# A change to a kernel

A Trainium2 kernel in Tile. Each change is traced through the code before it is run; then its result is given, and at the end why.

## The inputs

From the reference program:

~~~python
kernel_name = 'mk_perceiver_d1_seqx_r2_46bd22'
~~~

The reference program's inputs, by name, type and shape:

~~~text
x: float32 [16, 64, 2048]
ctx_4096: float32 [16, 1601, 2048]
L0_xattn_conv_w: float32 [1, 2, 7]
L0_xattn_bn_gamma: float32 [1]
L0_xattn_bn_beta: float32 [1]
L0_attn_wq: float32 [2048, 2048]
L0_attn_wk: float32 [2048, 512]
L0_attn_wv: float32 [2048, 512]
L0_attn_wo: float32 [2048, 2048]
L0_ffn_gate_w: float32 [8, 2048]
L0_ffn_base_w: float32 [2048, 2048]
L0_ffn_base_b: float32 [2048]
L0_ffn_lora_A: float32 [8, 16, 2048]
L0_ffn_lora_B: float32 [8, 2048, 16]
~~~

## The kernel

This version passes the check below. Parts that the changes do not touch are left out, as marked.

~~~python
from contextlib import ExitStack
import numpy as np
import concourse.bass as bass
import concourse.tile as tile
from concourse import mybir
from concourse._compat import with_exitstack
F32 = mybir.dt.float32
F32R = mybir.dt.float32r
BF16 = mybir.dt.bfloat16
U8 = mybir.dt.uint8
AF = mybir.ActivationFunctionType
ALU = mybir.AluOpType
AX = mybir.AxisListType
P = 128
B, S, D = 16, 64, 2048
T = B * S
NC = D // P
CTX = 1601
K_TOP = 38
# ... lines 20 to 22 left out
E, R = 8, 16
HALF = T // 2
HB = B // 2
CK = 4
REST = CTX - S
CUT = 53
# ... lines 29 to 34 stand in the diff
BIG = float(np.finfo(np.float32).max)
GONE = float(np.finfo(np.float32).min)
PAD = -3.0e38
C_ID, C_COS, C_SIN, C_MASK, C_ONE, C_SHIFT = 0, 128, 192, 256, 320, 321
N_SHIFT = 390
N_CONST = C_SHIFT + N_SHIFT
# ... lines 41 to 71 left out
def block_kernel(ctx: ExitStack, tc: tile.TileContext, xT, cT, cst, cw, gamma, beta,
# ... lines 73 to 75 left out
    const = ctx.enter_context(tc.tile_pool(name="const", bufs=1))
    big = ctx.enter_context(tc.tile_pool(name="big", bufs=1))
    psj = ctx.enter_context(tc.tile_pool(name="psj", bufs=4, space=PSUM))
    psa = ctx.enter_context(tc.tile_pool(name="psa", bufs=4, space=PSUM))
    dram = ctx.enter_context(tc.tile_pool(name="dram", bufs=1, space=bass.MemoryType.DRAM))
    def bank(name):
        return psa.tile([P, 512], F32, tag="psa", name=name)
    def jbank(name):
        return psj.tile([P, 512], F32, tag="psj", name=name)
    mean_w = const.tile([P, P], F32, name="mean_w")
    nc.vector.memset(mean_w, 1.0 / D)
    eps = const.tile([P, 1], F32, name="eps")
# ... lines 88 to 92 left out
    std0 = const.tile([P, T], F32, name="std0")
    rstds = const.tile([P, 2, HALF], F32, name="rstds")
    gate = const.tile([P, 2, NC, B], F32, name="gate")
    y_d = [dram.tile([NC, P, HALF], F32, name=f"y_d{h}") for h in range(2)]
    def crucial_any(ap, X, pooled):
        for b in range(B):
            h, b8 = divmod(b, HB)
            sel = ap.tile([P, NC, 72], F32, tag="sel", name=f"any_sel_{b}")
            for k in range(NC):
# ... lines 102 to 105 left out
                for r in range(4):
                    nc.vector.max(out=m8[:, r, :], in_=c)
                    nc.vector.match_replace(
                        out=c, in_to_replace=m8[:, r, :], in_values=c, imm_value=GONE)
                last = ap.tile([P, 72], F32, tag="last", name=f"any_last_{b}_{k}")
                nc.scalar.copy(last[:, :S], c[:, :S])
                nc.vector.max(out=last[:, S:], in_=c)
                nc.vector.match_replace(
                    out=sel[:, k, :], in_to_replace=last[:, S:], in_values=last, imm_value=GONE)
            mk = ap.tile([P, NC, S], U8, tag="mk", name=f"any_mk_{b}", bufs=1)
            nc.vector.tensor_scalar(mk, sel[:, :, :S], GONE, None, ALU.is_equal)
            nc.scalar.dma_start(out=m_rows(b), in_=mk)
            f = ap.tile([P, NC, S], F32, tag="f", name=f"any_f_{b}", bufs=1)
            for _ in pool_features(f, mk, X[h][:, :, b8 * S:(b8 + 1) * S], pooled[:, :, :, :, b]):
                pass
    def pool_features(f, mk, x, out):
        nc.vector.tensor_tensor(f, mk, x, ALU.mult)
        yield
        for side in range(2):
            for what, op in enumerate((ALU.max, ALU.add)):
# ... lines 126 to 132 stand in the diff
        quarter = cp.tile([P, P], BF16, name="quarter")
# ... lines 134 to 140 stand in the diff
            pm = bank(f"pm0_{h}")
            for k in range(NC):
                nc.tensor.matmul(pm, mean_w, X[h][:, k, :], start=(k == 0), stop=(k == NC - 1))
            nc.scalar.copy(mean0[:, cols], pm)
            yield
            pv = bank(f"pv0_{h}")
# ... lines 147 to 153 stand in the diff
            nc.scalar.activation(std0[:, cols], pv, AF.Sqrt, bias=eps)
            nc.vector.reciprocal(rstds[:, h, :], std0[:, cols])
            yield
            for k in range(NC):
                eng = nc.gpsimd if k % 2 else nc.vector
                eng.tensor_tensor(X[h][:, k, :], X[h][:, k, :], rstds[:, h, :], ALU.mult)
                yield
        def negated(dst, p, tmp, eng):
            eng.tensor_scalar(tmp, p, 0.0, 1.0 - BELOW, ALU.is_lt, ALU.mult)
            eng.tensor_scalar(tmp, tmp, -1.0, None, ALU.add)
# ... lines 164 to 177 stand in the diff
        def signs(out, c, bias, n=REST):
            nc.scalar.activation(junk[:, :n], c, AF.Sign, bias=bias, scale=BELOW, accum_out=out)
        def counts(out, cs, ps, nm):
            n = len(cs)
            y = cp.tile([P, 2, REST + 3], BF16, tag="cmp", name=f"cmp_{nm}", bufs=2)
            for i in range(n):
                nc.vector.tensor_scalar(y[:, i, :REST], cs[i], ps[i], None, ALU.is_gt)
            pc = bank(f"pc_{nm}")[:, :n * CUT].rearrange("p (i c) -> p i c", i=n)
            for j in range(REST // CUT):
# ... lines 187 to 198 stand in the diff
            d = small(g, f"d{nm}")
            nc.gpsimd.tensor_scalar(c, count, limit, None, ALU.is_le)
            nc.gpsimd.tensor_scalar(d, count, limit, None, ALU.is_gt)
            ca, db = small(g, f"ca{nm}", 2, n), small(g, f"db{nm}", 2, n)
            cb, db_ = (v.unsqueeze(2).unsqueeze(3).to_broadcast([P, G, 2, n]) for v in (c, d))
# ... lines 204 to 206 left out
            return ca
        def round1(g):
            b, k = divmod(g * G, NC)
# ... lines 210 to 224 stand in the diff
        def on_act(g):
            return g % (NC // G) != NC // G - 1
        def round3(g):
            b, k = divmod(g * G, NC)
            q = group.pop(g)
            cs, n3 = q["chosen"], batch[b]["n3"]
# ... lines 231 to 238 stand in the diff
            v = [cp.tile(shape[:2], F32, tag=f"pv{i}_{shape[1]}", name=f"pv{i}_{nm}", bufs=1)
                 for i in range(3)]
            eq, pr = (cp.tile(shape, F32, tag=f"pick{i}_{shape[1]}", name=f"pick{i}_{nm}", bufs=1)
                      for i in range(2))
            nc.vector.tensor_tensor(eq, icst[:, I_1:I_1 + n].unsqueeze(1).to_broadcast(shape),
                                    m.unsqueeze(2).to_broadcast(shape), ALU.is_equal)
            nc.vector.tensor_tensor(pr, eq, top, ALU.mult)
            nc.vector.tensor_reduce(v[0], pr, AX.X, ALU.add)
            nc.vector.tensor_scalar(v[2], m, 0.0, BIG, ALU.is_equal, ALU.mult)
            nc.vector.tensor_tensor(v[0], v[0], v[2], ALU.add)
            nc.vector.tensor_tensor(pr[:, :, 1:], eq[:, :, :n - 1], top[:, :, 1:], ALU.mult)
            nc.vector.tensor_reduce(v[1], pr[:, :, 1:], AX.X, ALU.add)
            return v[0], v[1]
        def end_batch(b):
            q = batch.pop(b)
            s1, s2, n3 = q["s1"], q["s2"], q["n3"]
            h, b8 = divmod(b, HB)
# ... lines 256 to 265 left out
            th, nxt = picked(m, q["top"][:, :, 0, :], 8, f"{b}")
# ... lines 267 to 271 left out
            yield
            mk = cp.tile([P, NC, S], U8, tag="mk", name=f"mk_{b}", bufs=2)
            nc.vector.tensor_tensor(mk, q["cand"], th.unsqueeze(2).to_broadcast([P, NC, S]),
                                    ALU.is_ge)
            nc.scalar.dma_start(out=m_rows(b), in_=mk)
            yield
            f = cp.tile([P, NC, S], F32, tag="f", name=f"f_{b}", bufs=1)
            yield from pool_features(f, mk, X[h][:, :, b8 * S:(b8 + 1) * S],
                                     pooled[:, :, :, :, b])
        def rest_of(b0, b1, J):
            nb = b1 - b0
            n, h = nb * NC, b0 // HB
            cols = slice(b0 * NC, b1 * NC)
            def t(shape, nm, dt=F32):
                return cp.tile(shape, dt, tag=f"r_{nm}", name=f"r_{nm}_{b0}", bufs=1)
            e8 = t([P, 8], "e8")
            nc.vector.max(out=e8, in_=enc[:, cols])
# ... lines 289 to 295 stand in the diff
                e = e8[:, j:j + 1]
                nc.vector.tensor_scalar(rowf[:, j, 0:1], e, -1.0, 0.0, ALU.add, ALU.max)
                nc.vector.tensor_scalar(rowf[:, j, 0:1], rowf[:, j, 0:1], float(P),
                                        icst[:, I_P:I_P + 1], ALU.mult, ALU.add)
            nc.vector.tensor_copy(row[:, :, 0], rowf[:, :, 0])
# ... lines 301 to 307 stand in the diff
            for j in range(J):
                ej = eq[:, j].rearrange("p b k -> p (b k)")
                nc.vector.tensor_scalar(ej, ids[:, cols], e8[:, j:j + 1], None, ALU.is_equal)
                nc.vector.tensor_tensor(tmp, ej, icst[:, I_ROW + b0 * NC:I_ROW + b1 * NC],
                                        ALU.mult)
                nc.vector.tensor_reduce(rowf[:, j, 1:2], tmp, AX.X, ALU.add)
# ... lines 314 to 316 left out
            eb = t([P, J, nb], "eb")
            nc.vector.tensor_reduce(eb, eq, AX.X, ALU.add)
            yield
            mine = t([P, nb, S], "wide")
            st = t([P, J, 2, S], "st")
            tc_ = slice(b0 * S, b1 * S)
            for j in range(J):
                for i, src in enumerate((mean0[:, tc_], rstds.rearrange("p h t -> p (h t)")[:, tc_])):
                    nc.vector.tensor_tensor(
                        mine, src.rearrange("p (b s) -> p b s", s=S),
                        eb[:, j].unsqueeze(2).to_broadcast([P, nb, S]), ALU.mult)
                    nc.vector.tensor_reduce(st[:, j, i], mine.rearrange("p b s -> p s b"), AX.X,
                                            ALU.add)
                yield
            nc.vector.tensor_tensor(xr, xr, st[:, :, 0], ALU.subtract)
            nc.vector.tensor_tensor(xr, xr, st[:, :, 1], ALU.mult)
# ... lines 333 to 341 stand in the diff
            na, nv = t([P, J], "na"), t([P, J], "nv")
            nc.vector.memset(w, 0.0)
            opts = top[:, :, :, :15]
            cut = S + ON_ACT
            for step in (8, 4, 2, 1):
                yield
# ... lines 348 to 355 stand in the diff
                nc.vector.tensor_scalar(cond, nv, K_TOP - step - ON_ACT / 2, None, ALU.is_le)
                nc.vector.scalar_tensor_tensor(w, cond, float(step), w, ALU.mult, ALU.add)
                if step > 1:
                    r = step - 1
                    nxt, alt = t([P, J, 2, r], f"opt{step}"), t([P, J, 2, r], f"alt{step}")
                    cb = cond.unsqueeze(2).unsqueeze(3).to_broadcast([P, J, 2, r])
                    nc.vector.tensor_tensor(nxt, opts[:, :, :, step:], cb, ALU.mult)
                    nc.vector.tensor_scalar(cond, cond, 0.0, None, ALU.is_equal)
                    nc.vector.tensor_tensor(alt, opts[:, :, :, :r], cb, ALU.mult)
                    nc.vector.tensor_tensor(nxt, nxt, alt, ALU.add)
# ... lines 366 to 374 stand in the diff
            yield
            f, vals = t([P, J, S], "f"), t([P, 2, 2, J], "vals")
            for _ in pool_features(f, mk, xr, vals):
                pass
            part = pooled[:, :, :, :, b0:b1].rearrange("p a s k b -> p (a s) b k")
            here = t([P, 4, nb, NC], "wide")
            for j in range(J):
                yield
                v4 = vals[:, :, :, j].rearrange("p a s -> p (a s)")
                nc.vector.tensor_tensor(
                    here.rearrange("p a b k -> p a (b k)"),
                    eq[:, j].rearrange("p b k -> p (b k)").unsqueeze(1).to_broadcast([P, 4, n]),
                    v4.unsqueeze(2).to_broadcast([P, 4, n]), ALU.mult)
                nc.vector.tensor_scalar(eq[:, j], eq[:, j], 0.0, None, ALU.is_equal)
                for a in range(4):
                    nc.vector.tensor_tensor(part[:, a], part[:, a], eq[:, j], ALU.mult)
                    nc.vector.tensor_tensor(part[:, a], part[:, a], here[:, a], ALU.add)
# ... lines 392 to 394 left out
            nc.vector.tensor_reduce(some, eb, AX.X, ALU.add)
            nc.vector.tensor_tensor(bad, bad, some, ALU.mult)
            for j in range(J):
                nc.vector.tensor_tensor(over, over, bad[:, j:j + 1], ALU.max)
        groups, per = B * NC // G, NC // G
        aside = []
        norms = {}
        def advance(gen, steps=1):
            for _ in range(steps):
                if next(gen, True) is True:
                    return True
            return False
        def pooling():
            for b in range(B):
                while b not in ended or norms[b // HB] is not None:
                    yield
                yield from end_batch(b)
# ... lines 412 to 448 stand in the diff
                if advance(gen):
                    aside.remove(gen)
    X = [big.tile([P, NC, HALF], F32, tag=f"half{h}", name=f"X{h}") for h in range(2)]
    m_d = dram.tile([B * P * NC + P, S], U8, name="m_d")
    def m_rows(b):
        return m_d[b * P * NC:(b + 1) * P * NC, :].rearrange("(p k) c -> p k c", k=NC)
    with tc.tile_pool(name="gate", bufs=1) as gp:
# ... lines 456 to 530 stand in the diff
    def split(hi, lo, src):
        nc.scalar.copy(hi, src)
        nc.vector.tensor_tensor(lo, src, hi.bitcast(F32), ALU.subtract)
    def weights(src, nm):
        raw = wp.tile([P, 512], F32, tag="raw", name=f"w_{nm}", bufs=4)
        nc.sync.dma_start(out=raw, in_=src)
        hi = wp.tile([P, 512], F32R, tag="hi", name=f"wh_{nm}")
        lo = wp.tile([P, 512], F32R, tag="lo", name=f"wl_{nm}")
        split(hi, lo, raw)
# ... lines 540 to 544 left out
    def operand(h, nm):
        return tuple(spool.tile([P, NC, HALF], F32R, tag=f"s{i}", name=f"s{i}_{nm}{h}")
                     for i in range(2))
    def project(wsrc, xs, nm, last=True):
        out = jbank(f"pp_{nm}")
        for c in range(NC // CK):
            hi, lo = weights(wsrc[:, c * 512:(c + 1) * 512], f"{nm}_{c}")
            for i in range(CK):
                k = c * CK + i
                cols = slice(i * P, (i + 1) * P)
# ... lines 555 to 603 stand in the diff
        nc.vector.tensor_tensor(t, mean, mean, ALU.mult)
        nc.vector.tensor_tensor(t, pv, t, ALU.subtract)
# ... lines 606 to 617 stand in the diff
    def split_heads(Q, xs):
        for k in range(NC):
            src = grouped(Q)[:, k // REPS, k % REPS // 2, :, k % 2, :]
            split(*(v[:, k, :].rearrange("p (b s) -> p b s", s=S) for v in xs), src)
    cosb, sinb = (csb[:, c:c + S].unsqueeze(1).to_broadcast([P, HB, S]) for c in (C_COS, C_SIN))
    maskb = csb[:, C_MASK:C_MASK + S].unsqueeze(1).to_broadcast([P, HB, S])
    def rotated(dst, p, nm):
        sw = tp.tile([P, HALF], F32, tag="ta", name=f"sw_{nm}")
        for i in range(4):
            j = i ^ 1
            nc.scalar.copy(sw[32 * i:32 * i + 32, :], p[32 * j:32 * j + 32, :])
        t = tp.tile([P, HALF], F32, tag="tb", name=f"t_{nm}")
        t, p, sw = (v.rearrange("p (b s) -> p b s", s=S) for v in (t, p, sw))
# ... lines 631 to 644 stand in the diff
                    w = weights(wk[k], f"k{h}_{k}")
                    for m in range(4):
                        cols = slice(m * P, (m + 1) * P)
                        product(pk[m], [v[:, cols] for v in w], x, first, last)
                if pv:
                    w = weights(wv[k], f"v{h}_{k}")
# ... lines 651 to 661 stand in the diff
            "p (k y b r s) -> p k y b r s", k=KP, y=2, b=HB, r=2)
    def queries(h, xs, kp, Q):
        for r in range(REPS):
            p = project(wq[kp * REPS + r], xs, f"q{h}_{kp}_{r}")
            rotated(grouped(Q)[:, kp, r // 2, :, r % 2, :], p, f"q{h}_{kp}_{r}")
    def attention(h, kp, Q, V, KT):
        pt = tp.tile([P, 2, 4, 2, P], F32, tag="pt", name=f"pt{h}_{kp}", bufs=1)
        for e in range(2):
            er = slice(64 * e, 64 * e + 64)
            for y in range(2):
                nm = f"{h}_{kp}_{e}_{y}"
                psc = bank(f"psc_{nm}").rearrange("p (b s) -> p b s", s=S)
                for b in range(HB):
                    tok = slice(b * S, (b + 1) * S)
                    nc.tensor.matmul(
                        psc[:, b, :], grouped(Q)[er, kp, y, b].rearrange("p r s -> p (r s)"),
                        KT[er, kp, tok], start=True, stop=True)
                sc = tp.tile([P, HB, S], F32, tag="sc", name=f"sc_{nm}")
                nc.vector.tensor_tensor(sc, psc, maskb, ALU.add)
                mx = tp.tile([P, HB], F32, tag="mx", name=f"mx_{nm}")
                nc.vector.tensor_reduce(mx, sc, AX.X, ALU.max)
                nc.vector.tensor_tensor(
                    sc, sc, mx.unsqueeze(2).to_broadcast([P, HB, S]), ALU.subtract)
                nc.scalar.activation(sc, sc, AF.Exp, scale=1.0 / 8)
                sm = tp.tile([P, HB], F32, tag="sm", name=f"sm_{nm}")
                nc.vector.tensor_reduce(sm, sc, AX.X, ALU.add)
                nc.vector.reciprocal(sm, sm)
                nc.gpsimd.tensor_tensor(
                    sc, sc, sm.unsqueeze(2).to_broadcast([P, HB, S]), ALU.mult)
                ppt = bank(f"ppt_{nm}").rearrange("p (b n) -> p b n", n=P)
                for i in range(4):
                    nc.tensor.transpose(
                        ppt[:, i, :], sc[:, 2 * i:2 * i + 2, :].rearrange("p b s -> p (b s)"),
                        ident)
                nc.scalar.copy(pt[:, e, :, y, :], ppt)
        for i2 in range(0, 4, 2):
            for b2 in range(2):
                br = slice(64 * b2, 64 * b2 + 64)
                po = bank(f"po{h}_{kp}_{i2}_{b2}").rearrange("p (i n) -> p i n", i=2)
                for e in range(2):
                    kv = 2 * kp + e
                    for i in range(2):
                        nc.tensor.matmul(po[64 * e:64 * e + 64, i, :],
                                         V[br, i2 + i, kv * HD:(kv + 1) * HD],
                                         pt[br, e, i2 + i, :, :], start=True, stop=True)
                for y in range(2):
                    dst = grouped(Q)[:, kp, y, 2 * i2 + b2:2 * i2 + b2 + 3:2]
                    nc.scalar.copy(dst.rearrange("p b r s -> p b (r s)"),
                                   po[:, :, y * P:(y + 1) * P])
    def oproj(h, xs, m, X2):
        yl = tp.tile([P, HALF], F32, tag="ta", name=f"yl{h}_{m}")
# ... lines 713 to 715 left out
    def norm3(h, X2):
        cols = slice(h * HALF, (h + 1) * HALF)
        mean, rstd = std0[:, cols], rstds[:, h, :]
        acc = tp.tile([P, HALF], F32, tag="acc0", name=f"acc3_{h}", bufs=1)
# ... lines 720 to 724 left out
        pm = bank(f"pm3_{h}")
        nc.tensor.matmul(pm, mean_w, acc, start=True, stop=True)
        nc.scalar.copy(mean, pm)
        nc.vector.tensor_tensor(mean0[:, cols], mean0[:, cols], mean, ALU.add)
        acc = tp.tile([P, HALF], F32, tag="acc1", name=f"acc4_{h}", bufs=1)
        for k in range(NC):
# ... lines 731 to 734 left out
            else:
                sq = tp.tile([P, HALF], F32, tag="tb", name=f"sq3_{h}_{k}")
                nc.scalar.activation(sq, x, AF.Square)
                nc.vector.tensor_tensor(acc, acc, sq, ALU.add)
        pv = bank(f"pv3_{h}")
        nc.tensor.matmul(pv, mean_w, acc, start=True, stop=True)
        nc.scalar.activation(rstd, pv, AF.Sqrt, bias=eps)
# ... lines 742 to 744 left out
            t = tp.tile([P, HALF], F32, tag="tb", name=f"xn_{h}_{k}")
# ... lines 746 to 752 left out
    def experts(h, xs):
        NT = HALF // P
        pg = bank(f"pg{h}")
        for k in range(NC):
            cols = slice(k * E, (k + 1) * E)
            product(pg[:E, :], [g[:, cols] for g in GW[:2]], (xs[0][:, k, :], xs[1][:, k, :]),
                    k == 0, k == NC - 1)
        lgT = tp.tile([P, HALF], F32, tag="ta", name=f"lgT{h}")
# ... lines 761 to 764 left out
        lg = tp.tile([P, NT, E + 6], F32, name=f"lg{h}", tag="lg", bufs=1)
# ... lines 766 to 768 left out
        two = tp.tile([P, NT, 8], F32, name=f"two{h}", tag="two", bufs=1)
# ... lines 770 to 774 left out
        for t in range(NT):
            nc.vector.match_replace(out=sel[:, t, :], in_to_replace=two[:, t, :],
                                    in_values=lg[:, t, :], imm_value=GONE)
# ... lines 778 to 786 left out
        wx = tp.tile([P, NT, E, R], F32, name=f"wx{h}", tag="ta")
# ... lines 788 to 794 left out
        low = tp.tile([P, HALF], F32, tag="tb", name=f"low{h}")
# ... lines 796 to 798 left out
        both = tp.tile([P, 2, HALF], F32R, tag="pt", name=f"parts{h}", bufs=1)
        parts = both[:, 0, :], both[:, 1, :]
        split(*parts, low)
        return parts
    def ffn(h, xs, X2, low):
        cols = slice(h * HALF, (h + 1) * HALF)
        for m in range(NC):
            if m % 4 == 0:
                w = weights(lb[:, m * P:(m + 4) * P], f"lb{h}_{m}")
            p = project(bw[m], xs, f"b{h}_{m}", last=False)
            lc = slice(m % 4 * P, (m % 4 + 1) * P)
            product(p, [v[:, lc] for v in w], low, False, True)
            res = tp.tile([P, HALF], F32, tag="ta", name=f"res_{h}_{m}")
            nc.vector.scalar_tensor_tensor(
                res, p, BB[:, m:m + 1], X2[:, m, :], ALU.add, ALU.add)
            nc.vector.tensor_tensor(res, res, mean0[:, cols], ALU.add)
# ... lines 815 to 828 stand in the diff
        attention(0, kp, Q0, V, KT)
    xs = operand(1, "x")
    split_half(X[1], xs)
    Q1 = new_half(1, "Q")
    for kp in range(KP):
        queries(1, xs, kp, Q1)
    V, KT = keys_values(1, xs, False)
    xs = operand(0, "o")
    split_heads(Q0, xs)
# ... lines 838 to 845 stand in the diff
    X2[1] = new_half(1, "X2_")
    for m in range(NC):
        oproj(1, xs, m, X2[1])
    xs = operand(0, "f")
# ... lines 850 to 853 left out
    xs = operand(1, "f")
# ... lines 855 to 857 left out
def blocks(w):
    k, m = w.shape
# ... lines 860 to 863 left out
def kernel(x, ctx_4096, L0_xattn_conv_w, L0_xattn_bn_gamma, L0_xattn_bn_beta, L0_attn_wq,
# ... lines 865 to 869 left out
    ins = {
# ... lines 871 to 878 left out
        "xr": a(x).transpose(0, 2, 1).reshape(B * D, S),
# ... lines 880 to 892 left out
    for name, v in ins.items():
        arrays[f"in_{name}_dram"] = v = np.ascontiguousarray(v)
# ... lines 895 to 901 stand in the diff
~~~

## The check

Each version is built for the chip and then run in the instruction-level simulator with its race detector on. The run must end, and the outputs must be finite and agree with the reference within bounds. A version can fail by a data race, a semaphore race, a deadlock, NaN or inf, wrong values, a read of memory that it has not written, or a refusal by the build. The simulator fills memory that was never written with NaN and refuses most reads of bytes that still belong to an earlier tile. Tile gives a tile its slot at its first write; tiles of one tag take their slots in the order in which the code first writes them, while other ready work may be reordered; a deadlock over slots is found when the kernel is built.

## Change 1, to the kernel above

~~~diff
--- before.py
+++ after.py
@@ -29,6 +29,7 @@
 G = 2
 AHEAD = 2
 SEARCHED = (0, 8, 2), (8, 15, 2), (15, 16, 1)
+HURRY = 500
 ON_ACT = 740
 BELOW = 1.0 - 2.0 ** -24
 EPS = 1e-5
@@ -126,7 +127,10 @@
                 nc.vector.tensor_reduce(out[:, what, side], f, AX.X, op)
                 yield
             if side == 0:
-                nc.gpsimd.tensor_tensor(f, x, f, ALU.subtract)
+                for i in range(0, f.shape[1], 4):
+                    part = slice(i, min(i + 4, f.shape[1]))
+                    nc.gpsimd.tensor_tensor(f[:, part], x[:, part], f[:, part], ALU.subtract)
+                    yield
     def crucial(cp, X, pooled, over):
         icst = cp.tile([P, N_IDX], F32, name="icst")
         nc.scalar.dma_start(out=icst, in_=idx)
@@ -134,7 +138,7 @@
         nc.vector.tensor_scalar(quarter, ident, 0.25, None, ALU.mult)
         enc = cp.tile([P, B * NC], F32, name="enc")
         ids = icst[:, I_KB:I_KB + B * NC]
-        junk = cp.tile([P, REST], BF16, name="junk")
+        junk = cp.tile([P, REST], mybir.dt.int8, name="junk")
         batch, group = {}, {}
         def ln1(h):
             cols = slice(h * HALF, (h + 1) * HALF)
@@ -147,7 +151,7 @@
             for k in range(NC):
                 eng = nc.gpsimd if k % 2 else nc.vector
                 eng.tensor_tensor(X[h][:, k, :], X[h][:, k, :], mean0[:, cols], ALU.subtract)
-                sq = cp.tile([P, HALF], F32, tag="sq", name=f"sq0_{h}_{k}", bufs=1)
+                sq = cp.tile([P, HALF], F32, tag="f", name=f"sq0_{h}_{k}", bufs=1)
                 nc.scalar.activation(sq, X[h][:, k, :], AF.Square)
                 nc.tensor.matmul(pv, mean_w, sq, start=(k == 0), stop=(k == NC - 1))
                 yield
@@ -164,14 +168,14 @@
             eng.tensor_tensor(dst, p, tmp, ALU.mult)
         def start_batch(b):
             q = batch[b] = {}
-            c = q["cand"] = cp.tile([P, NC, S], F32, tag="cand", name=f"cand{b}", bufs=3)
+            c = q["cand"] = cp.tile([P, NC, S], F32, tag="cand", name=f"cand{b}", bufs=2)
             nc.scalar.dma_start(out=c, in_=cc[b].rearrange("p (k c) -> p k c", k=NC))
             top = q["top"] = cp.tile([P, NC, 2, 8], F32, tag="top", name=f"top_{b}", bufs=4)
             for nm in ("s1", "s2", "n3"):
                 q[nm] = cp.tile([P, NC], F32, tag=nm, name=f"{nm}_{b}", bufs=4)
             for k in range(NC):
                 nc.vector.max(out=top[:, k, 0, :], in_=c[:, k, :])
-                if k % 4 == 3:
+                if k % 8 == 7:
                     yield
             t = cp.tile([P, NC, 8], F32, tag="neg", name=f"neg_{b}", bufs=1)
             negated(top[:, :, 1, :], top[:, :, 0, :], t, nc.gpsimd)
@@ -187,12 +191,14 @@
                 nc.tensor.matmul(pc, quarter, y[:, :n, j * CUT:(j + 1) * CUT],
                                  start=(j == 0), stop=(j == REST // CUT - 1))
             nc.vector.tensor_reduce(out, pc, AX.X, ALU.add)
+        def column_tile(nm):
+            return cp.tile([P, CTX], F32, tag="ctx", name=nm, bufs=11)
         def load(g):
             b, k = divmod(g * G, NC)
-            c = cp.tile([P, G, CTX], F32, tag="ctx", name=f"ctx{g}", bufs=5)[:, :, :REST]
+            cs = [column_tile(f"ctx{g}_{i}")[:, :REST] for i in range(G)]
             for i in range(G):
-                nc.sync.dma_start(out=c[:, i, :], in_=cT[b, (k + i) * P:(k + i + 1) * P, S:])
-            group[g] = {"c": c}
+                nc.sync.dma_start(out=cs[i], in_=cT[b, (k + i) * P:(k + i + 1) * P, S:])
+            group[g] = {"c": cs}
         def small(g, nm, *shape):
             return cp.tile([P, G, *shape], F32, tag=nm, name=f"{nm}_{g}", bufs=3)
         def choose(g, nm, n, c, count, limit, a, b):
@@ -210,15 +216,14 @@
             q, top, ks = group[g], batch[b]["top"], slice(k, k + G)
             sg = small(g, "sg")
             for i in range(G):
-                signs(sg[:, i:i + 1], q["c"][:, i, :], top[:, k + i, 1, 3:4])
+                signs(sg[:, i:i + 1], q["c"][i], top[:, k + i, 1, 3:4])
             q["chosen"] = choose(g, "1", 3, batch[b]["s1"][:, ks], sg, 2.0 * 34 - REST,
                                  top[:, ks, :, 4:7], top[:, ks, :, 0:3])
         def round2(g):
             b, k = divmod(g * G, NC)
             q, cs, ks = group[g], group[g]["chosen"], slice(k, k + G)
             n2 = small(g, "n2")
-            counts(n2, [q["c"][:, i, :] for i in range(G)],
-                   [cs[:, i, 0, 1:2] for i in range(G)], f"2_{g}")
+            counts(n2, q["c"], [cs[:, i, 0, 1:2] for i in range(G)], f"2_{g}")
             nc.gpsimd.tensor_tensor(n2, n2, batch[b]["s1"][:, ks], ALU.add)
             q["chosen"] = choose(g, "2", 1, batch[b]["s2"][:, ks], n2, 36 / 4,
                                  cs[:, :, :, 2:3], cs[:, :, :, 0:1])
@@ -231,8 +236,8 @@
             a = 0
             if on_act(g):
                 a = 1
-                signs(n3[:, k:k + 1], q["c"][:, 0, :], cs[:, 0, 1, :])
-            counts(n3[:, k + a:k + G], [q["c"][:, i, :] for i in range(a, G)],
+                signs(n3[:, k:k + 1], q["c"][0], cs[:, 0, 1, :])
+            counts(n3[:, k + a:k + G], q["c"][a:],
                    [cs[:, i, 0, :] for i in range(a, G)], f"3_{g}")
         def picked(m, top, n, nm):
             shape = list(top.shape)
@@ -289,7 +294,7 @@
             nc.vector.tensor_tensor(over, over, e8[:, J:J + 1], ALU.max)
             eq = t([P, J, nb, NC], "eq")
             row, rowf = t([P, J, 2], "row", mybir.dt.int32), t([P, J, 2], "rowf")
-            c = cp.tile([P, J, CTX], F32, tag="ctx", name=f"r_c_{b0}", bufs=5)
+            c = [column_tile(f"r_c_{b0}_{j}") for j in range(J)]
             xr = t([P, J, S], "xr")
             tmp = t([P, n], "tmp")
             for j in range(J):
@@ -301,7 +306,7 @@
             for j in range(J):
                 at = bass.IndirectOffsetOnAxis(ap=row[:, j, 0:1], axis=0)
                 nc.gpsimd.indirect_dma_start(
-                    out=c[:, j, :], out_offset=None,
+                    out=c[j], out_offset=None,
                     in_=cT.rearrange("b l c -> (b l) c"), in_offset=at)
                 nc.gpsimd.indirect_dma_start(out=xr[:, j, :], out_offset=None, in_=xr_d,
                                              in_offset=at)
@@ -333,9 +338,9 @@
             top = t([P, J, 2, 16], "top")
             left = t([P, S], "left")
             for j in range(J):
-                nc.vector.max(out=top[:, j, 0, :8], in_=c[:, j, :S])
+                nc.vector.max(out=top[:, j, 0, :8], in_=c[j][:, :S])
                 nc.vector.match_replace(out=left, in_to_replace=top[:, j, 0, :8],
-                                        in_values=c[:, j, :S], imm_value=GONE)
+                                        in_values=c[j][:, :S], imm_value=GONE)
                 nc.vector.max(out=top[:, j, 0, 8:], in_=left)
             negated(top[:, :, 1, :], top[:, :, 0, :], t([P, J, 16], "neg"), nc.vector)
             w, cond = t([P, J], "w"), t([P, J], "cond")
@@ -348,8 +353,8 @@
                 p = opts[:, :, :, step - 1:step]
                 for j in range(J):
                     y = cp.tile([P, REST], BF16, tag="cmp", name=f"r_y_{b0}_{step}_{j}", bufs=2)
-                    signs(na[:, j:j + 1], c[:, j, S:cut], p[:, j, 1, :], ON_ACT)
-                    nc.vector.tensor_scalar(y[:, :CTX - cut], c[:, j, cut:], p[:, j, 0, :], None,
+                    signs(na[:, j:j + 1], c[j][:, S:cut], p[:, j, 1, :], ON_ACT)
+                    nc.vector.tensor_scalar(y[:, :CTX - cut], c[j][:, cut:], p[:, j, 0, :], None,
                                             ALU.is_gt, op1=ALU.add, accum_out=nv[:, j:j + 1])
                 nc.vector.scalar_tensor_tensor(nv, na, 0.5, nv, ALU.mult, ALU.add)
                 nc.vector.tensor_tensor(nv, nv, w, ALU.add)
@@ -366,9 +371,8 @@
                     opts = nxt
             th, nx = picked(w, top[:, :, 0, :], 16, f"r{b0}")
             mk = t([P, J, S], "mk", U8)
-            nc.vector.tensor_tensor(mk, c[:, :, :S], th.unsqueeze(2).to_broadcast([P, J, S]),
-                                    ALU.is_ge)
             for j in range(J):
+                nc.vector.tensor_scalar(mk[:, j], c[j][:, :S], th[:, j:j + 1], None, ALU.is_ge)
                 nc.gpsimd.indirect_dma_start(
                     out=m_d, out_offset=bass.IndirectOffsetOnAxis(ap=row[:, j, 1:2], axis=0),
                     in_=mk[:, j, :], in_offset=None)
@@ -412,37 +416,42 @@
                 for unit in SEARCHED:
                     if unit[1] == b + 1:
                         aside.append(rest_of(*unit))
+        def load_x(h, k):
+            nc.scalar.dma_start(out=X[h][:, k, :], in_=xT[k * P:(k + 1) * P,
+                                                          h * HALF:(h + 1) * HALF])
         ended = set()
         norms = {h: ln1(h) for h in range(2)}
         aside.append(pooling())
         for _ in start_batch(0):
             pass
+        for k in range(NC):
+            load_x(0, k)
         starting = None
         for g in range(-AHEAD, groups + 2):
             if g + AHEAD < groups:
                 load(g + AHEAD)
-            for h, first in ((0, -AHEAD), (1, 24)):
-                if first <= g < first + 8:
-                    for k in (2 * (g - first), 2 * (g - first) + 1):
-                        nc.scalar.dma_start(out=X[h][:, k, :], in_=xT[
-                            k * P:(k + 1) * P, h * HALF:(h + 1) * HALF])
-            if 0 <= g - 2 < groups:
-                round3(g - 2)
-                if (g - 2) % per == per - 1:
-                    ended.add((g - 2) // per)
-            if 0 <= g - 1 < groups:
-                round2(g - 1)
+            if 24 <= g < 32:
+                for k in (2 * (g - 24), 2 * (g - 24) + 1):
+                    load_x(1, k)
+            with tc.high_priority(offset=HURRY):
+                if 0 <= g < groups:
+                    round1(g)
+                if 0 <= g - 1 < groups:
+                    round2(g - 1)
+                if 0 <= g - 2 < groups:
+                    round3(g - 2)
+            if 0 <= g - 2 < groups and (g - 2) % per == per - 1:
+                ended.add((g - 2) // per)
             if 0 <= g < groups:
-                round1(g)
-                if g % per == 2 and g // per + 1 < B:
+                if g % per == 4 and g // per + 1 < B:
                     starting = start_batch(g // per + 1)
                 if starting and advance(starting):
                     starting = None
-            for h, first, pace in ((0, 6, 3), (1, 36, 1)):
+            for h, first, pace in ((0, -1, 10), (1, 36, 1)):
                 if g >= first and norms[h] and advance(norms[h], pace):
                     norms[h] = None
             for gen in list(aside):
-                if advance(gen):
+                if advance(gen, 2):
                     aside.remove(gen)
         while aside:
             for gen in list(aside):
@@ -456,75 +465,88 @@
         pooled = gp.tile([P, 2, 2, NC, B], F32, name="pooled")
         over = gp.tile([P, 1], F32, name="over")
         nc.vector.memset(over, 0.0)
+        band = gp.tile([P, 2, 3 * P], F32, name="band")
+        gab = gp.tile([P, 2], F32, name="gab")
+        nc.scalar.dma_start(out=gab[:, 0:1], in_=gamma.partition_broadcast(P))
+        nc.scalar.dma_start(out=gab[:, 1:2], in_=beta.partition_broadcast(P))
+        part = gp.tile([P, 2], F32, name="part")
+        stat = gp.tile([P, 2, 2], F32, name="stat")
+        rs = gp.tile([P, 2], F32, name="rs")
+        with tc.tile_pool(name="bands", bufs=1) as bp:
+            band_c = bp.tile([P, N_SHIFT], F32, name="band_c")
+            nc.scalar.dma_start(out=band_c, in_=cst[:, C_SHIFT:C_SHIFT + N_SHIFT])
+            wsb = bp.tile([P, 14], F32, name="wsb")
+            nc.scalar.dma_start(out=wsb, in_=cw.partition_broadcast(P))
+            for ch in range(2):
+                for t in range(7):
+                    shift = band_c[:, t:t + 3 * P]
+                    w = wsb[:, ch * 7 + t:ch * 7 + t + 1]
+                    if t == 0:
+                        nc.vector.tensor_scalar(band[:, ch, :], shift, w, None, ALU.mult)
+                    else:
+                        nc.vector.scalar_tensor_tensor(
+                            band[:, ch, :], shift, w, band[:, ch, :], ALU.mult, ALU.add)
+        def gates():
+            for side, n in ((0, K_TOP), (1, S - K_TOP)):
+                v = pooled[:, 1, side, :, :]
+                nc.vector.tensor_scalar(v, v, 1.0 / S, S / n, ALU.mult, ALU.mult)
+            pz = bank("pz")
+            pz4 = pz.rearrange("p (s k b) -> p s k b", s=2, k=NC)
+            for ch in range(2):
+                nc.tensor.matmul(pz4, band[:, ch, P:2 * P], pooled[:, ch, :, :, :],
+                                 start=(ch == 0), stop=False)
+            for ch in range(2):
+                nc.tensor.matmul(pz4[:, :, :NC - 1, :], band[:, ch, :P], pooled[:, ch, :, 1:, :],
+                                 start=False, stop=False)
+                nc.tensor.matmul(pz4[:, :, 1:, :], band[:, ch, 2 * P:],
+                                 pooled[:, ch, :, :NC - 1, :], start=False, stop=(ch == 1))
+            g2 = gate.rearrange("p s k b -> p s (k b)")
+            nc.vector.tensor_copy(g2, pz.rearrange("p (s n) -> p s n", s=2))
+            for what in range(2):
+                if what == 0:
+                    nc.vector.tensor_reduce(part, g2, AX.X, ALU.add)
+                else:
+                    sq = pooled[:, 0].rearrange("p s k b -> p s (k b)")
+                    for side in range(2):
+                        nc.vector.tensor_scalar(
+                            g2[:, side, :], g2[:, side, :], stat[:, 0, side:side + 1], None,
+                            ALU.subtract)
+                    nc.vector.tensor_tensor(sq, g2, g2, ALU.mult)
+                    nc.vector.tensor_reduce(part, sq, AX.X, ALU.add)
+                pst = bank(f"pst_{what}")
+                nc.tensor.matmul(pst[:, :2], mean_w, part, start=True, stop=True)
+                nc.vector.tensor_scalar(stat[:, what, :], pst[:, :2], 1.0 / 16, None, ALU.mult)
+            nc.scalar.activation(rs, stat[:, 1, :], AF.Sqrt, bias=eps)
+            nc.vector.reciprocal(rs, rs)
+            for side in range(2):
+                g = g2[:, side, :]
+                nc.vector.tensor_scalar(g, g, rs[:, side:side + 1], gab[:, 0:1],
+                                        ALU.mult, ALU.mult)
+                nc.vector.tensor_scalar(g, g, gab[:, 1:2], 0.0, ALU.add, ALU.max)
+            nc.scalar.activation(g2, g2, AF.Sigmoid)
+            nc.vector.tensor_tensor(gate[:, 0], gate[:, 0], gate[:, 1], ALU.subtract)
+        def load_masks():
+            for h in range(2):
+                n = HB * P * NC
+                nc.sync.dma_start(
+                    out=M[:, h * HB:(h + 1) * HB].rearrange("p b k c -> p b (k c)"),
+                    in_=m_d[h * n:(h + 1) * n, :].rearrange("(b p k) c -> p b (k c)", p=P, k=NC))
         with tc.tile_pool(name="count", bufs=1) as cp:
             crucial(cp, X, pooled, over)
+        kvp = ctx.enter_context(tc.tile_pool(name="kvp", bufs=1, side="right"))
+        M = kvp.tile([P, B, NC, S], U8, tag="kv", name="M")
         pany = bank("pany")
         nc.tensor.matmul(pany[:1, :1], over, csb[:, C_ONE:C_ONE + 1], start=True, stop=True)
         some = gp.tile([1, 1], mybir.dt.int32, name="some")
         nc.vector.tensor_copy(some, pany[:1, :1])
+        load_masks()
+        gates()
         again = nc.values_load(some, min_val=0, max_val=P)
         with tc.If(again > 0):
             with tc.tile_pool(name="again", bufs=2) as ap:
                 crucial_any(ap, X, pooled)
-        for side, n in ((0, K_TOP), (1, S - K_TOP)):
-            v = pooled[:, 1, side, :, :]
-            nc.vector.tensor_scalar(v, v, 1.0 / S, S / n, ALU.mult, ALU.mult)
-        band_c = gp.tile([P, N_SHIFT], F32, name="band_c")
-        nc.scalar.dma_start(out=band_c, in_=cst[:, C_SHIFT:C_SHIFT + N_SHIFT])
-        wsb = gp.tile([P, 14], F32, name="wsb")
-        nc.scalar.dma_start(out=wsb, in_=cw.partition_broadcast(P))
-        gsb = gp.tile([P, 1], F32, name="gsb")
-        nc.scalar.dma_start(out=gsb, in_=gamma.partition_broadcast(P))
-        bsb = gp.tile([P, 1], F32, name="bsb")
-        nc.scalar.dma_start(out=bsb, in_=beta.partition_broadcast(P))
-        band = gp.tile([P, 2, 3 * P], F32, name="band")
-        for ch in range(2):
-            for t in range(7):
-                shift = band_c[:, t:t + 3 * P]
-                w = wsb[:, ch * 7 + t:ch * 7 + t + 1]
-                if t == 0:
-                    nc.vector.tensor_scalar(band[:, ch, :], shift, w, None, ALU.mult)
-                else:
-                    nc.vector.scalar_tensor_tensor(
-                        band[:, ch, :], shift, w, band[:, ch, :], ALU.mult, ALU.add)
-        pz = bank("pz")
-        pz4 = pz.rearrange("p (s k b) -> p s k b", s=2, k=NC)
-        for ch in range(2):
-            nc.tensor.matmul(pz4, band[:, ch, P:2 * P], pooled[:, ch, :, :, :],
-                             start=(ch == 0), stop=False)
-        for ch in range(2):
-            nc.tensor.matmul(pz4[:, :, :NC - 1, :], band[:, ch, :P], pooled[:, ch, :, 1:, :],
-                             start=False, stop=False)
-            nc.tensor.matmul(pz4[:, :, 1:, :], band[:, ch, 2 * P:], pooled[:, ch, :, :NC - 1, :],
-                             start=False, stop=(ch == 1))
-        g2 = gate.rearrange("p s k b -> p s (k b)")
-        nc.vector.tensor_copy(g2, pz.rearrange("p (s n) -> p s n", s=2))
-        part = gp.tile([P, 2], F32, name="part")
-        stat = gp.tile([P, 2, 2], F32, name="stat")
-        for what in range(2):
-            if what == 0:
-                nc.vector.tensor_reduce(part, g2, AX.X, ALU.add)
-            else:
-                sq = pooled[:, 0].rearrange("p s k b -> p s (k b)")
-                for side in range(2):
-                    nc.vector.tensor_scalar(
-                        g2[:, side, :], g2[:, side, :], stat[:, 0, side:side + 1], None,
-                        ALU.subtract)
-                nc.vector.tensor_tensor(sq, g2, g2, ALU.mult)
-                nc.vector.tensor_reduce(part, sq, AX.X, ALU.add)
-            pst = bank(f"pst_{what}")
-            nc.tensor.matmul(pst[:, :2], mean_w, part, start=True, stop=True)
-            nc.vector.tensor_scalar(stat[:, what, :], pst[:, :2], 1.0 / 16, None, ALU.mult)
-        rs = gp.tile([P, 2], F32, name="rs")
-        nc.scalar.activation(rs, stat[:, 1, :], AF.Sqrt, bias=eps)
-        nc.vector.reciprocal(rs, rs)
-        for side in range(2):
-            g = g2[:, side, :]
-            nc.vector.tensor_scalar(g, g, rs[:, side:side + 1], gsb, ALU.mult, ALU.mult)
-            nc.vector.tensor_scalar(g, g, bsb, 0.0, ALU.add, ALU.max)
-        nc.scalar.activation(g2, g2, AF.Sigmoid)
-    nc.vector.tensor_tensor(gate[:, 0], gate[:, 0], gate[:, 1], ALU.subtract)
-    kvp = ctx.enter_context(tc.tile_pool(name="kvp", bufs=1))
+            load_masks()
+            gates()
     spool = ctx.enter_context(tc.tile_pool(name="spool", bufs=1))
     wp = ctx.enter_context(tc.tile_pool(name="wp", bufs=3))
     tp = ctx.enter_context(tc.tile_pool(name="tp", bufs=2))
@@ -555,49 +577,33 @@
                 product(out, (hi[:, cols], lo[:, cols]), (xs[0][:, k, :], xs[1][:, k, :]),
                         k == 0, last and k == NC - 1)
         return out
-    M = kvp.tile([P, B, NC, S], U8, tag="kv", name="M")
-    for h in range(2):
-        n = HB * P * NC
-        nc.sync.dma_start(out=M[:, h * HB:(h + 1) * HB].rearrange("p b k c -> p b (k c)"),
-                          in_=m_d[h * n:(h + 1) * n, :].rearrange("(b p k) c -> p b (k c)",
-                                                                  p=P, k=NC))
-    def mixed(h):
+    def mixed(h, k, sums):
         cols = slice(h * HALF, (h + 1) * HALF)
+        u = tp.tile([P, HALF], F32, tag="ta", name=f"u_{h}_{k}")
+        for b in range(HB):
+            bc = slice(b * S, (b + 1) * S)
+            g1, g0 = (gate[:, s, k, h * HB + b:h * HB + b + 1] for s in range(2))
+            mk = M[:, h * HB + b, k, :]
+            if b < 4:
+                nc.scalar.activation(u[:, bc], mk, AF.Identity, bias=g0, scale=g1)
+            else:
+                nc.vector.tensor_scalar(u[:, bc], mk, g1, g0, ALU.mult, ALU.add)
+        nc.vector.tensor_tensor(u, u, std0[:, cols], ALU.add)
+        x = X[h][:, k, :]
+        nc.vector.tensor_tensor(x, x, u, ALU.mult)
+        sq = tp.tile([P, HALF], F32, tag="tb", name=f"sq1_{h}_{k}")
+        nc.scalar.activation(sq, x, AF.Square)
         if h == 0:
-            pm, pv = bank(f"pm1_{h}"), bank(f"pv1_{h}")
-        acc = [tp.tile([P, HALF], F32, tag=f"acc{i}", name=f"acc{i}_{h}", bufs=1) for i in range(2)] if h else None
-        for k in range(NC):
-            u = tp.tile([P, HALF], F32, tag="ta", name=f"u_{h}_{k}")
-            for b in range(HB):
-                bc = slice(b * S, (b + 1) * S)
-                g1, g0 = (gate[:, s, k, h * HB + b:h * HB + b + 1] for s in range(2))
-                if b < 4:
-                    nc.scalar.activation(u[:, bc], M[:, h * HB + b, k, :], AF.Identity, bias=g0, scale=g1)
+            nc.tensor.matmul(sums[0], mean_w, x, start=(k == 0), stop=(k == NC - 1))
+            nc.tensor.matmul(sums[1], mean_w, sq, start=(k == 0), stop=(k == NC - 1))
+        else:
+            for i, v in enumerate((x, sq)):
+                if k == 0:
+                    nc.gpsimd.tensor_copy(sums[i], v)
                 else:
-                    nc.vector.tensor_scalar(u[:, bc], M[:, h * HB + b, k, :], g1, g0, ALU.mult, ALU.add)
-            nc.vector.tensor_tensor(u, u, std0[:, cols], ALU.add)
-            x = X[h][:, k, :]
-            nc.vector.tensor_tensor(x, x, u, ALU.mult)
-            sq = tp.tile([P, HALF], F32, tag="tb", name=f"sq1_{h}_{k}")
-            nc.scalar.activation(sq, x, AF.Square)
-            if h == 0:
-                nc.tensor.matmul(pm, mean_w, x, start=(k == 0), stop=(k == NC - 1))
-                nc.tensor.matmul(pv, mean_w, sq, start=(k == 0), stop=(k == NC - 1))
-            elif k == 0:
-                nc.gpsimd.tensor_copy(acc[0], x)
-                nc.gpsimd.tensor_copy(acc[1], sq)
-            else:
-                nc.gpsimd.tensor_tensor(acc[0], acc[0], x, ALU.add)
-                nc.vector.tensor_tensor(acc[1], acc[1], sq, ALU.add)
-        return (pm, pv) if h == 0 else acc
-    def moments(h, sums):
+                    nc.gpsimd.tensor_tensor(sums[i], sums[i], v, ALU.add)
+    def moments(h, pm, pv):
         cols = slice(h * HALF, (h + 1) * HALF)
-        if h:
-            pm, pv = bank(f"pm1_{h}"), bank(f"pv1_{h}")
-            nc.tensor.matmul(pm, mean_w, sums[0], start=True, stop=True)
-            nc.tensor.matmul(pv, mean_w, sums[1], start=True, stop=True)
-        else:
-            pm, pv = sums
         mean, rstd = std0[:, cols], rstds[:, h, :]
         nc.scalar.copy(mean, pm)
         t = tp.tile([P, HALF], F32, tag="ta", name=f"m2_{h}")
@@ -606,12 +612,13 @@
         nc.scalar.activation(t, t, AF.Sqrt, bias=eps)
         nc.vector.reciprocal(rstd, t)
         nc.vector.tensor_tensor(mean0[:, cols], mean0[:, cols], mean, ALU.add)
-    def normed(h):
-        for k in range(NC):
-            x = X[h][:, k, :]
-            nc.vector.tensor_tensor(x, x, std0[:, h * HALF:(h + 1) * HALF], ALU.subtract)
-            nc.scalar.dma_start(out=y_d[h][k], in_=x)
-            nc.vector.tensor_tensor(x, x, rstds[:, h, :], ALU.mult)
+    def normed(h, k, xs=None):
+        x = X[h][:, k, :]
+        nc.vector.tensor_tensor(x, x, std0[:, h * HALF:(h + 1) * HALF], ALU.subtract)
+        nc.scalar.dma_start(out=y_d[h][k], in_=x)
+        nc.vector.tensor_tensor(x, x, rstds[:, h, :], ALU.mult)
+        if xs:
+            split(xs[0][:, k, :], xs[1][:, k, :], x)
     def split_half(src, xs):
         for k in range(NC):
             split(xs[0][:, k, :], xs[1][:, k, :], src[:, k, :])
@@ -631,14 +638,16 @@
         nc.vector.tensor_tensor(t, p, cosb, ALU.mult)
         nc.gpsimd.tensor_tensor(sw, sw, sinb, ALU.mult)
         nc.vector.tensor_tensor(dst, t, sw, ALU.add)
-    def keys_values(h, xs, both):
-        KV = kvp.tile([P, 2, 4, HALF], F32, tag="kv", name=f"KV{h}")
-        V, KT = KV[:, 0], KV[:, 1]
-        steps = [(0, 1)] if both else [(0,), (1,)]
+    def keys_values(h, xs, both, before=None):
+        steps = [(0, 1)] if both else [(1,), (0,)]
+        KV = None
         for step in steps:
-            pk = [jbank(f"pk{h}_{m}") for m in range(4)] if 1 in step else None
-            pv = [(bank if both else jbank)(f"pv{h}_{m}") for m in range(4)] if 0 in step else None
+            pk = ([(bank if both else jbank)(f"pk{h}_{m}") for m in range(4)]
+                  if 1 in step else None)
+            pv = [jbank(f"pv{h}_{m}") for m in range(4)] if 0 in step else None
             for k in range(NC):
+                if before:
+                    before(k)
                 x = xs[0][:, k, :], xs[1][:, k, :]
                 first, last = k == 0, k == NC - 1
                 if pk:
@@ -651,11 +660,15 @@
                     for m in range(4):
                         cols = slice(m * P, (m + 1) * P)
                         product(pv[m], [v[:, cols] for v in x], w, first, last)
+            if KV is None:
+                KV = kvp.tile([P, 2, 4, HALF], F32, tag="kv", name=f"KV{h}")
+                V, KT = KV[:, 0], KV[:, 1]
+            for m in range(4):
+                if pv:
+                    (nc.vector.tensor_copy if m % 2 else nc.scalar.copy)(V[:, m, :], pv[m])
             for m in range(4):
                 if pk:
                     rotated(KT[:, m, :].rearrange("p (b s) -> p b s", s=S), pk[m], f"k{h}_{m}")
-                if pv:
-                    nc.scalar.copy(V[:, m, :], pv[m])
         return V, KT
     def grouped(Q):
         return Q.rearrange("p k t -> p (k t)").rearrange(
@@ -815,14 +828,25 @@
             nc.scalar.dma_start(out=outT[m * P:(m + 1) * P, cols], in_=res)
     def new_half(h, nm):
         return big.tile([P, NC, HALF], F32, tag=f"half{h}", name=f"{nm}{h}")
-    moments(0, mixed(0))
-    normed(0)
+    sums = bank("pm1_0"), bank("pv1_0")
+    for k in range(NC):
+        mixed(0, k, sums)
+    moments(0, *sums)
     xs = operand(0, "x")
-    split_half(X[0], xs)
-    sums = mixed(1)
-    V, KT = keys_values(0, xs, True)
-    moments(1, sums)
-    normed(1)
+    sums = [tp.tile([P, HALF], F32, tag=f"acc{i}", name=f"acc{i}", bufs=1) for i in range(2)]
+    def before(k):
+        normed(0, k, xs)
+        if k:
+            mixed(1, k - 1, sums)
+        if k == NC - 1:
+            mixed(1, k, sums)
+    V, KT = keys_values(0, xs, True, before)
+    pm, pv = bank("pm1_1"), bank("pv1_1")
+    nc.tensor.matmul(pm, mean_w, sums[0], start=True, stop=True)
+    nc.tensor.matmul(pv, mean_w, sums[1], start=True, stop=True)
+    moments(1, pm, pv)
+    for k in range(NC):
+        normed(1, k)
     Q0 = new_half(0, "Q")
     for kp in range(KP):
         queries(0, xs, kp, Q0)
@@ -838,8 +862,8 @@
     X2 = [new_half(0, "X2_"), None]
     for m in range(NC):
         oproj(0, xs, m, X2[0])
-        if m % 4 == 3:
-            attention(1, m // 4, Q1, V, KT)
+        if m % 3 == 0 and m < 12:
+            attention(1, m // 3, Q1, V, KT)
     norm3(0, X2[0])
     xs = operand(1, "o")
     split_heads(Q1, xs)
@@ -895,7 +919,7 @@
         args.append(nc.dram_tensor(f"in_{name}_dram", v.shape, mybir.dt.from_np(v.dtype),
                                    kind="ExternalInput").ap())
     args.append(nc.dram_tensor("out_0_dram", (D, T), F32, kind="ExternalOutput").ap())
-    with tile.TileContext(nc) as tc:
+    with tile.TileContext(nc, schedule_with_timeline_sim=True) as tc:
         block_kernel(tc, *args)
     r = run_bass_kernel_spmd(nc, [arrays], core_ids=[0])
     return np.ascontiguousarray(r.results[0]["out_0_dram"].T).reshape(B, S, D)
~~~

### Trace

1. The hunks in order.
 - `HURRY`: a constant.
 - `pool_features`: one GpSimd subtract becomes slices of 4 with yields.
 - `junk`: BF16 to int8.
 - `sq0`: tag `sq` becomes tag `f`, bufs=1.
 - `cand`: bufs 3 to 2; yields in `start_batch` every 8.
 - Context: `[P, G, CTX]` x5 becomes `[P, CTX]` x11 in tag `ctx`; `round1`, `round3`, `rest_of` index lists.
 - `mk` in `rest_of`: one compare per j.
 - Main loop: X[0] loaded first, rounds in order 1, 2, 3 under `high_priority`, new paces.
 - Gate stage: band built before the search; `gates()` and `load_masks()` run before the If and again inside it; `kvp` opened on the right.
 - `mixed`, `moments`, `normed`, `keys_values`: taken per k and interleaved; pk for both=True moves to psa.
 - `attention(1, m // 3)` at m = 0, 3, 6, 9.
 - TileContext gets a scheduling flag.

2. `pool_features`. For `[P, 16, 64]` the slices are 0:4, 4:8, 8:12, 12:16. For J=2, `min(4, 2)` gives 0:2; for J=1, 0:1. All of f is rewritten before side 1 reduces it. Can X[h] change across the new yields? `pooling` starts batch b only when `norms[b // HB]` is None, and the writers of X[h] in the search, `load_x` and `ln1(h)`, are traced before that. Closed.

3. `junk` as int8. `signs` writes -1, 0 or 1, which int8 holds. The sum goes to `accum_out`, an F32 column, and the Trainium skill says the accumulator adds the fp32 results. Nothing reads `junk`.

4. `sq0` in tag `f` with one slot. Does `ln1` need the slot while `f_b` is unfinished? For h=0: steps of 10 start at g=-1. The printed yields are 1+16+1+16=34, so it ends at g=2, and `f_0` cannot come before that. For h=1: one step per g from g=36 to about 70, while `f_b` for b=4..7 is half-way through its generator. So `sq0_1_k` waits for the release of `f_b`, whose remaining accesses come later in the code. Those are GpSimd subtracts and Vector reduces on X[0] and `pooled`. None reads X[1], `pv0_1` or a bank. `sq0_1_k` then goes to one matmul and is released, and `f_{b+1}` follows. `pv0_1` holds one of four psa banks meanwhile, and `pc` tiles rotate through three. Even if `pc` waits for the first write of `pv0_1`, `f_b` does not wait for that `pc`, since its mask was already computed. No cycle.

5. `cand` with two slots. `cand_{b+1}` is loaded at g=8b+4 and needs `cand_{b-1}` released by the `mk` compare of `end_batch(b-1)`. Batch b-1 is ended at g=8b+1 (g-2 = 8(b-1)+7). If the compare is emitted after g=8b+4, the DMA waits, but the compare depends on `n3`, `s1`, `s2`, `top` and `cand` of b-1, not on that load. `cand_b` sits in the other slot. Closed.

6. Is `top` ready for the next batch? `start_batch(b+1)` begins at g%8==4: trip g=4 does k=0..7, g=5 does k=8..15, g=6 runs `negated` and ends. `round1` of batch b+1 is first traced at g=8 (mod 16 for b=0). It reads `top[:, :, 1, 3:4]`, written at g=6. For b=0 `start_batch(0)` is drained beforehand. Correct.

7. Rounds in the new order. At g=0 only `round1(0)`; at g=1 `round1(1)`, `round2(0)`; at g=2 `round1(2)`, `round2(1)`, `round3(0)`, where `group.pop(0)` comes last. At g=129 only `round3(127)`, then `ended` gets 15. `small` has 3 slots: `ca1_g` replaces `ca1_{g-3}`, last read by `round2(g-3)` at g-2. `high_priority` changes what is picked first; data dependencies and the first-write order within a tag stay.

8. Tag `ctx`, 11 slots. Loaded are groups g-2..g+2, 10 tiles. `rest_of` holds 2 across its search, leaving 9. The load of g+2 then waits until tiles of g-2 are released by `round3(g-2)`, which does not depend on that load. The first write of `r_c` needs `enc` of finished batches, whose loads are earlier in the code. `rest_of(15, 16)` is appended only after `rest_of(8, 15)` has ended, so at most 2 are held, and 9 remain. No cycle. Each tile is one shape, and `c[j][:, cut:]`, `c[j][:, :S]` stay within 1601. `out=c[j]` writes all 1601 columns before the reads.

9. `mk` per j: `mk[:, j]` is `[P, S]`, `th[:, j:j + 1]` is `[P, 1]`, and the scatter of j follows. Same values as the broadcast compare.

10. Space in the search: `ctx` goes from 5·12808=64040 to 11·6404=70444 (+6404); `junk` -1537; `sq` -2048; `cand` -4096; `band` was already in pool `gate` (0); `band_c` and `wsb` leave pool `gate` (-1616); small tiles under 100. Net about -2.8 KB. `band_c` and `wsb` are in pool `bands`, closed before `count`. The const tiles, `N_IDX` and several search tags are left out, so the total cannot be formed. A rough sum of the visible parts is high, near 205 KB of about 212,800 bytes, so this remains a modest risk.

11. `X[0]` loads: k=0..15 before the loop, `ln1(0)` from g=-1 reads them. X[1]: g=24..31 gives k=0..15, and `ln1(1)` starts at 36.

12. `gates()` twice. It scales `pooled[:, 1]` in place and overwrites `pooled[:, 0]` with squares. Would a second run see damaged input? `crucial_any` rewrites `pooled[:, :, :, :, b]` for all 16 b, both `what` and both sides, before the second `gates()`. `g2` is rewritten whole by the copy from `pz`, and the difference into `gate[:, 0]` follows each sigmoid. `band` and `gab` are only read. On the untaken path one run stands. Closed.

13. `load_masks()`: `m_d` rows 0..B·P·NC-1 are written by `end_batch` for each b, the scatters come after, and `M` is read in DRAM order that the tile framework tracks. In the If, `m_rows(b)` is rewritten and `M` reloaded. `M` is 16 KiB on the right; `count` is closed by then, and `again` is small. The left stack still closes in order (`gate` before `spool` opens).

14. PSUM in `keys_values(0, ..., True)`: pk takes 4 psa banks, pv 4 psj banks. `pm1_0` and `pv1_0` are last read in `moments(0, *sums)`. `before(k)` uses no bank: half 1 sums on GpSimd into SBUF tiles. `pm1_1` and `pv1_1` come after the rotations that free pk. Eight banks in all. No two groups share one.

15. `before`: k=0 does `normed(0, 0)`; k=7 does `normed(0, 7)`, `mixed(1, 6)`; k=15 does `normed(0, 15)`, `mixed(1, 14)`, `mixed(1, 15)`. Each `xs[k]` is split before `product` at k. `sums` start with the copies at k=0. `mixed(1)` reads `std0` of half 1, which `moments(1)` overwrites only afterwards. Correct.

16. Slot `kv`: `KV0` is first written after the k loop, past the last read of `M` in `mixed(1, 15)`. A tile made before the loop also would have been placed at first write. For h=1, steps (1,) then (0,): K is rotated into `KT`, then pv takes the jbanks, and V is copied. `attention(0)` with the old KV comes earlier in the code.

17. `attention(1, kp)` for kp=0..3 at m=0, 3, 6, 9: all four, before `split_heads(Q1, xs)`. `X2[0]` takes half0 after Q0 was split.

18. Weighing. No printed line yields a wrong value or a cycle. Residual risks are the unformed space total and banks allocated inside the If. The riskiest new access is `sq0_1_k` in the slot of `f_b`; it closes because the remaining lines of `pool_features` use only `f`, X[0] and `pooled`. The forecast is a pass.

Verdict before the run: it passes the check (chance of passing: 77 in 100).

### Result

The version passed the check.

## Why change 1 passed

A near version deadlocked:

~~~text
DeadlockException: Deadlock detected!
Tile lg1_28117 (needed by I-28118, InstMemset from kernel.py::779) is waiting for a slot of tag 'lg' of pool 'tp' (bufs=1); all of that tag's slots are held by lg0_26490.
Tile two1_28121 (needed by I-28122, InstMemset from kernel.py::783) is waiting for a slot of tag 'two' of pool 'tp' (bufs=1); all of that tag's slots are held by two0_26494.
Tile KV0_19346 (needed by I-19347, InstTensorCopy from kernel.py::668) is waiting for a slot of tag 'kv' of pool 'kvp' (bufs=1); all of that tag's slots are held by M_13780.
[cut]
~~~

From that version to this one:

~~~diff
--- before.py
+++ after.py
@@ -839,6 +839,7 @@
         if k:
             mixed(1, k - 1, sums)
+        if k == NC - 1:
+            mixed(1, k, sums)
     V, KT = keys_values(0, xs, True, before)
-    mixed(1, NC - 1, sums)
     pm, pv = bank("pm1_1"), bank("pv1_1")
     nc.tensor.matmul(pm, mean_w, sums[0], start=True, stop=True)
~~~

The tight place is tag `kv` of pool `kvp`, which has one slot and holds `M` until its last reader. The passing code calls `mixed(1, k, sums)` at `k == NC - 1` inside `before`. All reads of `M` are therefore traced ahead of the copies into `V` and the rotations into `KT` that first write `KV0`.

The near version called `mixed(1, NC - 1, sums)` after `keys_values`. Its message has `KV0_19346` waiting at an `InstTensorCopy` while `M_13780` holds the slot. `M` could not be released before the last `mixed`, which also needs `u_1_15` from tag `ta` of `tp`, with two slots.

The four `rotated` calls for the keys write their `sw` tiles in that tag earlier in the code. Each `sw` stays held until its result lands in `KT`, which is part of `KV0`. So `KV0` waits for `M`, `M` for the last `mixed`, and that for `ta` slots held behind `KV0`. The `ta` leg is likely; the printed part of the message names only the `kv` leg, and its `lg` and `two` lines do not name that pair.

The deciding rule comes from the stated check: a slot is given at first write, and tiles of one tag are first written in code order.

On a chip. No chip run of this version is shown, and a pass in the simulator leaves that open.

The trace in hindsight. The forecast was right. Step 16 decided it: `KV0` is first written "past the last read of `M` in `mixed(1, 15)`". It did not follow what a later read would do through tag `ta`, and step 18 named `sq0_1_k` as the riskiest access instead.

Step 4 is false in "`f_b` for b=4..7": the half-1 squares are traced at g=37 to 52, while batches 6 and 7 end only at g=57 and 65. Step 6 is false in "(mod 16 for b=0)": `round1` of batch b+1 is first traced at g=8(b+1).

Step 10's "near 205 KB" was a guess over left-out tiles. The pass settles the doubts about total space and about banks allocated inside the If for the build.

To carry over. When a new tile takes over a one-slot tag inside interleaved code, check that every read of the old tile is traced before the new tile's first write or does not depend on work behind that write, and follow the scratch tags that those late readers share with the new tile's writers.
